# Attention phase: causal masking for the row maxima moved from TensorE to VectorE, with the mask constant, scratch tile and start-up wait it needs

A Trainium2 kernel in raw Bass, reviewed for correctness before it was run.

## The reference

~~~python
import numpy as np
import jax
import jax.numpy as jnp
def _softmax(x, axis=-1):
    return jax.nn.softmax(x, axis=axis)
def _gelu(x):
    return jax.nn.gelu(x, approximate=True)
def _silu(x):
    return jax.nn.silu(x)
def _sigmoid(x):
    return jax.nn.sigmoid(x)
def _layernorm(x, axis=-1, eps=1e-05):
    m = jnp.mean(x, axis=axis, keepdims=True)
    v = jnp.var(x, axis=axis, keepdims=True)
    return (x - m) / jnp.sqrt(v + eps)
def _scatter_add(tgt, idx, src, axis=0):
    return tgt.at[idx].add(src)
def _segment_sum(src, seg, n):
    return jax.ops.segment_sum(src, seg, n)
kernel_name = 'mk_seq_postln_d1_jaxref_r4_b9217c'
def setup_inputs(seed: int=0):
    np.random.seed(seed)
    _w = jnp.asarray
    def _L0_attn_setup():
        import jax, jax.numpy as jnp
        import numpy as np
        B, S, D = (2, 512, 1024)
        NH, NKV = (32, 8)
        HD = D // NH
        NREP = NH // NKV
        SCALE = HD ** (-0.5)
        key = jax.random.key(seed)
        kx, kq, kk, kv, ko = jax.random.split(key, 5)
        s = 0.02
        return {'x': jax.random.normal(kx, (B, S, D), dtype=jnp.float32), 'wq': jax.random.normal(kq, (D, NH * HD), dtype=jnp.float32) * s, 'wk': jax.random.normal(kk, (D, NKV * HD), dtype=jnp.float32) * s, 'wv': jax.random.normal(kv, (D, NKV * HD), dtype=jnp.float32) * s, 'wo': jax.random.normal(ko, (NH * HD, D), dtype=jnp.float32) * s}
    _L0_attn_in = _L0_attn_setup()
    def _L0_ffn_setup():
        import jax, jax.numpy as jnp
        import numpy as np
        B, S, IN, OUT = (4, 512, 1024, 1024)
        E, K, R = (8, 2, 16)
        CAP_FACTOR = 3.0
        ALPHA = 1.0 / R
        LN_EPS = 1e-05
        key = jax.random.key(seed)
        ks = jax.random.split(key, 6)
        return {'x': jax.random.normal(ks[0], (B, S, IN), dtype=jnp.float32), 'weight': jax.random.normal(ks[1], (OUT, IN), dtype=jnp.float32) * 0.02, 'lora_A': jax.random.normal(ks[2], (E, IN, R), dtype=jnp.float32) / np.sqrt(R), 'lora_B': jax.random.normal(ks[3], (E, R, OUT), dtype=jnp.float32) * 0.02, 'gw1': jax.random.normal(ks[4], (4 * E, IN), dtype=jnp.float32) * 0.02, 'gb1': jnp.zeros((4 * E,), dtype=jnp.float32), 'ln_gamma': jnp.ones((4 * E,), dtype=jnp.float32), 'ln_beta': jnp.zeros((4 * E,), dtype=jnp.float32), 'gw2': jax.random.normal(ks[5], (E, 4 * E), dtype=jnp.float32) * 0.02, 'gb2': jnp.zeros((E,), dtype=jnp.float32)}
    _L0_ffn_in = _L0_ffn_setup()
    _d = {'L0_attn_x': _L0_attn_in['x'], 'L0_attn_wq': _L0_attn_in['wq'], 'L0_attn_wk': _L0_attn_in['wk'], 'L0_attn_wv': _L0_attn_in['wv'], 'L0_attn_wo': _L0_attn_in['wo'], 'L0_ffn_weight': _L0_ffn_in['weight'], 'L0_ffn_lora_A': _L0_ffn_in['lora_A'], 'L0_ffn_lora_B': _L0_ffn_in['lora_B'], 'L0_ffn_gw1': _L0_ffn_in['gw1'], 'L0_ffn_gb1': _L0_ffn_in['gb1'], 'L0_ffn_ln_gamma': _L0_ffn_in['ln_gamma'], 'L0_ffn_ln_beta': _L0_ffn_in['ln_beta'], 'L0_ffn_gw2': _L0_ffn_in['gw2'], 'L0_ffn_gb2': _L0_ffn_in['gb2']}
    _x0 = _d['L0_attn_x']
    _d['L0_attn_x'] = jax.random.normal(jax.random.fold_in(jax.random.key(seed), 1), (2, 2048, 1024), dtype=_x0.dtype)
    del _x0
    return _d
def reference(L0_attn_x, L0_attn_wq, L0_attn_wk, L0_attn_wv, L0_attn_wo, L0_ffn_weight, L0_ffn_lora_A, L0_ffn_lora_B, L0_ffn_gw1, L0_ffn_gb1, L0_ffn_ln_gamma, L0_ffn_ln_beta, L0_ffn_gw2, L0_ffn_gb2):
    def _L0_attn_ref(x, wq, wk, wv, wo):
        import jax, jax.numpy as jnp
        import numpy as np
        B, S, D = (2, 512, 1024)
        NH, NKV = (32, 8)
        HD = D // NH
        NREP = NH // NKV
        SCALE = HD ** (-0.5)
        b, s, _ = x.shape
        q = (x @ wq).reshape(b, s, NH, HD)
        k = (x @ wk).reshape(b, s, NKV, HD)
        v = (x @ wv).reshape(b, s, NKV, HD)
        k = jnp.repeat(k, NREP, axis=2)
        v = jnp.repeat(v, NREP, axis=2)
        scores = jnp.einsum('bihd,bjhd->bhij', q, k) * SCALE
        causal = jnp.tril(jnp.ones((s, s), dtype=bool))
        scores = jnp.where(causal, scores, jnp.finfo(scores.dtype).min)
        attn = jax.nn.softmax(scores, axis=-1)
        out = jnp.einsum('bhij,bjhd->bihd', attn, v)
        out = out.reshape(b, s, NH * HD)
        return out @ wo
    def _L0_ffn_ref(x, weight, lora_A, lora_B, gw1, gb1, ln_gamma, ln_beta, gw2, gb2):
        import jax, jax.numpy as jnp
        import numpy as np
        B, S, IN, OUT = (4, 512, 1024, 1024)
        E, K, R = (8, 2, 16)
        CAP_FACTOR = 3.0
        ALPHA = 1.0 / R
        LN_EPS = 1e-05
        orig_shape = x.shape
        xf = x.reshape(-1, orig_shape[-1])
        N = xf.shape[0]
        capacity = int(CAP_FACTOR * N / E)
        h = xf @ gw1.T + gb1
        mu = jnp.mean(h, axis=-1, keepdims=True)
        var = jnp.mean((h - mu) ** 2, axis=-1, keepdims=True)
        h = (h - mu) * jax.lax.rsqrt(var + LN_EPS) * ln_gamma + ln_beta
        h = jax.nn.relu(h)
        gates = h @ gw2.T + gb2
        top_v, top_i = jax.lax.top_k(gates, K)
        top_g = jax.nn.softmax(top_v, axis=-1)
        onehot = (top_i[..., None] == jnp.arange(E)).astype(xf.dtype)
        counts = onehot.sum(axis=0)
        allowed = (counts <= capacity).astype(xf.dtype)
        w = jnp.einsum('nke,nk,ke->ne', onehot, top_g, allowed)
        main = xf @ weight.T
        tmp = jnp.einsum('ni,eir->enr', xf, lora_A)
        tmp = tmp * w.T[:, :, None]
        lora = jnp.einsum('enr,ero->no', tmp, lora_B) * ALPHA
        out = main + lora
        return out.reshape(*orig_shape[:-1], weight.shape[0])
    x = L0_attn_x
    x = _layernorm(x + _L0_attn_ref(x, L0_attn_wq, L0_attn_wk, L0_attn_wv, L0_attn_wo), axis=-1)
    x = _layernorm(x + _L0_ffn_ref(x, L0_ffn_weight, L0_ffn_lora_A, L0_ffn_lora_B, L0_ffn_gw1, L0_ffn_gb1, L0_ffn_ln_gamma, L0_ffn_ln_beta, L0_ffn_gw2, L0_ffn_gb2), axis=-1)
    return x
_drawn_inputs = setup_inputs
def setup_inputs(seed=0):
    import zlib
    import numpy as np
    out = dict(_drawn_inputs(seed))
    spreads = {'L0_ffn_gb1': (0.0, 0.8),
     'L0_ffn_ln_gamma': (1.0, 0.6),
     'L0_ffn_ln_beta': (0.0, 0.8),
     'L0_ffn_gb2': (0.0, 0.369)}
    factors = {'L0_attn_wq': 5.303,
     'L0_attn_wk': 5.276,
     'L0_ffn_lora_A': 3.626,
     'L0_ffn_lora_B': 3.624,
     'L0_ffn_gw1': 4.077,
     'L0_ffn_gw2': 4.125}
    for name, (base, spread) in spreads.items():
        noise = np.random.default_rng([zlib.crc32(name.encode()), seed]).standard_normal(out[name].shape)
        drawn = base * np.exp(spread * noise) if base else spread * noise
        out[name] = jnp.asarray(drawn.astype(out[name].dtype))
    for name, factor in factors.items():
        out[name] = (out[name] * factor).astype(out[name].dtype)
    return out
~~~

## The kernel before

This version passed the check below.

Parts that the change does not touch are left out, as marked.

~~~python
import concourse.bass as bass
from concourse import mybir
from contextlib import ExitStack
import numpy as np
F32 = mybir.dt.float32
F32R = mybir.dt.float32r
BF16 = mybir.dt.bfloat16
I32 = mybir.dt.int32
U32 = mybir.dt.uint32
ALU = mybir.AluOpType
ACT = mybir.ActivationFunctionType
AX = mybir.AxisListType
P = 128
BANK = 512
B, S, D = 2, 2048, 1024
N = B * S
NH, NKV, HD = 32, 8, 32
REP = NH // NKV
KC = D // P
SCALE = HD ** -0.5
NEG = -1e30
E, R, TOPK = 8, 16, 2
GH = 4 * E
CAPACITY = int(3.0 * N / E)
LN_EPS = 1e-5
def make_identity(pool, ident, sem):
    pool.memset(ident[:, :], 0.0).then_inc(sem, 1)
    pool.wait_ge(sem, 1)
    pool.affine_select(out=ident[:, :], in_=ident[:, :], compare_op=ALU.not_equal, fill=1.0,
                       base=0, pattern=[[-1, P]], channel_multiplier=1).then_inc(sem, 1)
# ... lines 31 to 34 left out
def project_qkv(nc, sem, x, wq, wk, wv, q_hi, q_lo, k_hi, k_lo, v_d):
    TT = 512
    NT = N // TT
    SUB = TT // P
    KV = NKV * HD
    WC = D + 2 * KV
    QG, KG, VG = D // P, KV // P, SUB
    G = QG + KG + VG
    GB = 4
    TB = 4
    T_AT = 4
# ... lines 46 to 48 left out
    with ctx:
        sb = lambda name, shape, dt: ctx.enter_context(nc.sbuf_tensor(name, shape, dt))
# ... lines 51 to 60 left out
        tp = [ctx.enter_context(nc.psum_tensor(f"p1_tp{i}", [P, BANK], F32)) for i in range(TB)]
        acc = [ctx.enter_context(nc.psum_tensor(f"p1_acc{i}", [P, BANK], F32)) for i in range(GB)]
# ... lines 63 to 74 left out
        HALF = (QG + KG) // 2 * 32 + VG // 2 * 16
# ... lines 76 to 79 left out
        @block.gpsimd
        def _(pool):
            make_identity(pool, ident, ident_done)
        @block.sync
        def _(sp):
            def load_x(t):
                sp.dma_start(x_raw[:, :, :], x_t[t, :, :, :]).then_inc(x_in, 16)
            def load_w(k):
# ... lines 88 to 92 left out
                sp.dma_start(w_raw[:, k % 2, D + KV:WC], wv[rows, :]).then_inc(w_in[k % 2], 16)
            def tile(t, load=True):
                for g in range(G):
                    sp.wait_ge(evacuated, t * G + g + 1)
# ... lines 97 to 120 left out
            tile(NT - 3)
            tile(NT - 2, load=False)
            tile(NT - 1, load=False)
            for i in range(2):
                sp.wait_ge(stored[i], NT * HALF)
        @block.tensor
        def _(pe):
# ... lines 128 to 136 left out
            def product(t, par, g, k):
                xh, xl, bank = xT_hi[par], xT_lo[par], acc[(par * G + g) % GB]
                if g < QG + KG:
                    cols = slice(g * P, (g + 1) * P)
                    return matmul3(pe, bank[:, :], w_hi[:, k, cols], w_lo[:, k, cols],
                                   xh[:, k, :], xl[:, k, :], k == 0, k == KC - 1)
                rows = slice((g - QG - KG) * P, (g - QG - KG + 1) * P)
                return matmul3(pe, bank[:, 0:KV], xh[:, k, rows], xl[:, k, rows],
                               w_hi[:, k, D + KV:WC], w_lo[:, k, D + KV:WC], k == 0, k == KC - 1)
            def tile(t, par, begin=0, last=False):
                pe.wait_ge(xT_lo_done, (t + 1) * KC)
                for g in range(begin, G):
# ... lines 149 to 167 left out
            with pe.Fori(0, NT // 2 - 1) as i:
                tile(2 * i + 1, 1)
                tile(2 * i + 2, 0)
            tile(NT - 1, 1, last=True)
        @block.scalar
        def _(act):
            def split_x(t, par, k):
                act.wait_ge(transposed, t * KC + k + 1)
                act.activation(xT_hi[par][:, k, :], tp[k % TB][:, :], ACT.Copy).then_inc(xT_hi_done, 1)
            def tile(t, par, last=False):
                for g in range(G):
                    if g < QG + KG:
# ... lines 180 to 190 left out
            with act.Fori(0, NT // 2 - 1) as i:
                tile(2 * i + 1, 1)
                tile(2 * i + 2, 0)
            tile(NT - 1, 1, last=True)
        @block.vector
        def _(dve):
            def split_x(t, par, k):
                dve.wait_ge(xT_hi_done, t * KC + k + 1)
                dve.tensor_tensor(xT_lo[par][:, k, :], tp[k % TB][:, :], xT_hi[par][:, k, :].bitcast(F32),
                                  ALU.subtract).then_inc(xT_lo_done, 1)
            def tile(t, par, last=False):
                for g in range(G):
                    bank = acc[(par * G + g) % GB]
                    if g < QG + KG:
                        dve.wait_ge(out_hi_done, t * (QG + KG) + g + 1)
                        dve.tensor_tensor(out_lo[:, g % 2, :], bank[:, :], out_hi[:, g % 2, :].bitcast(F32),
                                          ALU.subtract).then_inc(evacuated, 1)
                    else:
                        dve.wait_ge(stored[g % 2], stored_before(t, g))
                        dve.wait_ge(group_done, t * G + g + 1)
                        dve.tensor_copy(v_out[:, g % 2, :], bank[:, 0:KV]).then_inc(evacuated, 1)
                    if T_AT <= g < T_AT + KC and not last:
                        split_x(t + 1, 1 - par, g - T_AT)
# ... lines 214 to 219 left out
            with dve.Fori(0, NT // 2 - 1) as i:
                tile(2 * i + 1, 1)
                tile(2 * i + 2, 0)
            tile(NT - 1, 1, last=True)
def attend(nc, sem, q_hi, q_lo, k_hi, k_lo, v_d, aT_d, den_d):
    NG = B * NKV
    CQ = 256
    NC = S // CQ
    CK = 512
    NK = S // CK
    SUB = CK // P
    NT = S // P
    ROWS = 3 * HD
    STEPS = [(c, t) for c in range(NC) for t in range(2 * c + 2)]
    NS = len(STEPS)
    FIRST_STEP = [STEPS.index((c, 0)) for c in range(NC)] + [NS]
    MOST = 5
    SLOTS = []
    for c in range(NC):
        n = 2 * c + 2
        parts = -(-n // MOST)
        cuts = [FIRST_STEP[c] + (n * i + parts - 1) // parts for i in range(parts + 1)]
        SLOTS += [(c, list(range(a, b))) for a, b in zip(cuts, cuts[1:])]
    NSL = len(SLOTS)
    SLOT_OF = {s: sl for sl, (_, steps) in enumerate(SLOTS) for s in steps}
    PB = 18
    assert NS % PB == 0
    def offset(s):
        c, t = STEPS[s]
        return P if t == 2 * c + 1 else 0
    POOLED = [2 * c - 1 if c > 1 else 0 for c in range(NC)]
    POOL_CHUNKS = [sum(m > 0 for m in POOLED[:c]) for c in range(NC + 1)]
    ADDS_BEFORE = [sum(max(0, m - 1) for m in POOLED[:c]) for c in range(NC + 1)]
    NADD = ADDS_BEFORE[NC]
    def adds_through(s):
        c, t = STEPS[s]
        return ADDS_BEFORE[c] + max(1, t)
    def pooled(s):
        c, t = STEPS[s]
        return t < POOLED[c]
    TLAG = 4
    def key_tiles(c, sub, j):
        return SUB if j < c else sub + 1
    units = [[("score", c, h, sub, j) for sub in range(SUB) for j in range(c + 1)
              for h in range(0, REP, SUB // key_tiles(c, sub, j))] for c in range(NK)]
    ITEMS = []
    for c in range(NK):
        ITEMS += units[c][:TLAG] + ([("maxrow", c - 1)] if c else []) + units[c][TLAG:]
    ITEMS.append(("maxrow", NK - 1))
    NI = len(ITEMS)
    def item_heads(i):
        return SUB // key_tiles(*(ITEMS[i][k] for k in (1, 3, 4)))
    def item_keys(i):
        return P * key_tiles(*(ITEMS[i][k] for k in (1, 3, 4)))
    def item_width(i):
        return CK if ITEMS[i][0] == "maxrow" else item_heads(i) * item_keys(i)
    def items_read(i):
        return sum(item[0] == "score" for item in ITEMS[:i + 1])
    NR = items_read(NI - 1)
    AHEAD = NI // 2
    ROW_AT = [ITEMS.index(("maxrow", c)) for c in range(NK)]
    FIRST_AHEAD = ROW_AT[0] + 1
    def place(marks):
        out = [[] for _ in range(NS)]
        for (s0, i0), (s1, i1) in zip(marks, marks[1:]):
            for i in range(i0, i1):
                out[s0 + (i - i0) * (s1 - s0) // (i1 - i0)].append((i // NI, i % NI))
        return out
    STEADY = place([(0, AHEAD), (NS, NI + AHEAD)])
    OPENING = place([(0, FIRST_AHEAD)] + [(FIRST_STEP[2 * c] - 2, ROW_AT[c] + 1) for c in range(1, NK)]
                    + [(NS, NI + AHEAD)])
    CLOSING = [[(ahead, i) for ahead, i in items if not ahead] for items in STEADY]
    QM = 3
    bank_of = lambda i: i % QM
    bank_user = lambda i: i - QM if i >= QM else max(x for x in range(NI) if x % QM == i) - NI
    def row_steps(placed):
        return [(s, ahead, ITEMS[i][1]) for s, items in enumerate(placed) for ahead, i in items
                if ITEMS[i][0] == "maxrow"]
    def at_least(engine, semaphore, value):
        if not isinstance(value, int) or value > 0:
            engine.wait_ge(semaphore, value)
    ctx = ExitStack()
    with ctx:
        sb = lambda name, shape, dt: ctx.enter_context(nc.sbuf_tensor(name, shape, dt))
        ps = lambda name, shape: ctx.enter_context(nc.psum_tensor(name, shape, F32))
        ident = sb("p2_ident", [P, P], F32)
        ident_bf = sb("p2_ident_bf", [P, P], BF16)
        mask_q = sb("p2_mask_q", [P, P], BF16)
        mask_k = sb("p2_mask_k", [P, P], BF16)
        ones = sb("p2_ones", [P, HD], F32)
        q_st = [sb(f"p2_q_st{i}", [P, NK, REP, CK], F32R) for i in range(2)]
        k_st = [sb(f"p2_k_st{i}", [P, S], F32R) for i in range(2)]
        v = [sb(f"p2_v{i}", [P, NT, HD], F32) for i in range(2)]
        probs = [sb(f"p2_probs{i}", [P, REP, CQ], F32) for i in range(PB)]
        psums = [sb(f"p2_psums{i}", [P, REP, CQ], F32) for i in range(2)]
        part_max = [sb(f"p2_part_max{c}", [P, REP, SUB, c + 1], F32) for c in range(NK)]
        row_max = [sb(f"p2_row_max{c}", [P, REP * SUB], F32) for c in range(NK)]
        neg_max = [sb(f"p2_neg_max{c}", [REP * SUB, P], F32R) for c in range(NK)]
        o_raw = [sb(f"p2_o_raw{i}", [P, 2 * CQ], F32) for i in range(2)]
        qm = [ps(f"p2_qm{i}", [P, BANK]) for i in range(QM)]
        km = [ps(f"p2_km{i}", [P, 2, BANK]) for i in range(2)]
        o_ps = ps("p2_o", [P, BANK])
        ident_done = sem("p2_ident_done")
        consts_done = sem("p2_consts_done")
        q_in = [[sem(f"p2_q_in{i}_{c}") for c in range(NK)] for i in range(2)]
        k_in = [[sem(f"p2_k_in{i}_{c}") for c in range(NK)] for i in range(2)]
        v_in = [sem(f"p2_v_in{i}") for i in range(2)]
        m_in = [[sem(f"p2_m_in{i}_{c}") for c in range(NK)] for i in range(2)]
        item_done = sem("p2_item_done")
        item_read = sem("p2_item_read")
        neg_done = sem("p2_neg_done")
        max_done = sem("p2_max_done")
# ... lines 332 to 337 left out
        o_stored = [sem(f"p2_o_stored{i}") for i in range(2)]
        held = sem("p2_held")
        block = ctx.enter_context(nc.Block())
        @block.sync
        def _(sp):
            def batch_head(n):
                b, g = (n >> (NKV.bit_length() - 1)) & (B - 1), n & (NKV - 1)
                return b, g
            def hold():
                sp.sem_inc(held, 1)
            def load_q(b, g, par, c):
                rows, cols = bass.ds(g * P, P), bass.ds(b * S + c * CK, CK)
                for at, src in ((0, q_hi), (HD, q_lo), (2 * HD, q_hi)):
                    sp.dma_start(q_st[par][at:at + HD, c, :, :].bitcast(F32),
                                 src[rows, cols].rearrange("(h d) t -> d h t", d=HD)).then_inc(q_in[par][c], 16)
            def load_k(b, g, par, c):
                rows, cols = bass.ds(g * HD, HD), bass.ds(b * S + c * CK, CK)
                for at, src in ((0, k_hi), (HD, k_hi), (2 * HD, k_lo)):
                    sp.dma_start(k_st[par][at:at + HD, c * CK:(c + 1) * CK].bitcast(F32), src[rows, cols]
                                 ).then_inc(k_in[par][c], 16)
            def load_v(b, g, par):
# ... lines 359 to 361 left out
            def send_max(m, par, c):
                sp.wait_ge(neg_done, m * NK + c + 1)
                hold()
                sp.dma_start(q_st[par][ROWS:ROWS + 1, c, :, :].bitcast(F32),
                             neg_max[c][:, :].bitcast(F32)).then_inc(m_in[par][c], 16)
            def store_o(n, b, g, c):
                sp.wait_ge(o_read, n * NC + c + 1)
                hold()
                cols = bass.ds(b * S + c * CQ, CQ)
                sp.dma_start(aT_d[bass.ds(g * P, P), cols], o_raw[c % 2][:, 0:CQ]).then_inc(o_stored[c % 2], 16)
                sp.dma_start(den_d[bass.ds(g * REP, REP), cols], o_raw[c % 2][0:P:HD, CQ:2 * CQ]
                             ).then_inc(o_stored[c % 2], 16)
            def group(n, par, placed, load=True, more=True):
                b, g = batch_head(n)
                b1, g1 = batch_head(n + 1)
# ... lines 377 to 387 left out
                for s, ahead, c in row_steps(placed):
                    events.append((s + 1.3, "next max" if ahead else "max", c))
                if started:
                    events.append((SLOTS[0][1][-1] + 0.8, "store o before", NC - 1))
                    if more:
                        events.append((SLOTS[0][1][-1] + 0.9, "load v", 0))
                for _, what, c in sorted(events):
                    if what == "load q":
                        sp.wait_ge(scored, n * NS + FIRST_STEP[2 * c + 2])
                        hold()
                        load_q(b2, g2, par, c)
                    elif what == "load k":
                        sp.wait_ge(scored, n * NS + FIRST_STEP[NC - 1] + SUB * (c + 1))
                        hold()
                        load_k(b2, g2, par, c)
                    elif what == "load v":
                        sp.wait_ge(slot_done, n * NSL)
                        hold()
                        load_v(b1, g1, 1 - par)
                    elif what == "store o":
                        store_o(n, b, g, c)
                    elif what == "store o before":
                        store_o(n - 1, *before, c)
                    elif what == "max":
                        send_max(n, par, c)
                    else:
                        send_max(n + 1, 1 - par, c)
            for g in range(2):
                for c in range(NK):
                    load_k(0, g, g, c)
                    load_q(0, g, g, c)
                load_v(0, g, g)
            for c in range(NK):
                if ROW_AT[c] < FIRST_AHEAD:
                    send_max(0, 0, c)
            group(0, 0, OPENING)
            with sp.Fori(0, NG // 2 - 2) as i:
                group(2 * i + 1, 1, STEADY)
                group(2 * i + 2, 0, STEADY)
            group(NG - 3, 1, STEADY)
            group(NG - 2, 0, STEADY, load=False)
            group(NG - 1, 1, CLOSING, load=False, more=False)
            store_o(NG - 1, B - 1, NKV - 1, NC - 1)
            for i in range(2):
                sp.wait_ge(o_stored[i], 32 * NG * NC // 2)
        @block.gpsimd
        def _(pool):
            make_identity(pool, ident, ident_done)
            pool.memset(ones[:, :], 1.0).then_inc(consts_done, 1)
            pool.memset(mask_q[:, :], 0.0).then_inc(ident_done, 1)
            pool.memset(mask_k[:, :], 0.0).then_inc(ident_done, 1)
            pool.wait_ge(ident_done, 4)
            pool.tensor_copy(ident_bf[:, :], ident[:, :]).then_inc(consts_done, 1)
            pool.affine_select(out=mask_q[:, :], in_=mask_q[:, :], compare_op=ALU.is_ge, fill=NEG,
                               base=0, pattern=[[-1, P]], channel_multiplier=1).then_inc(consts_done, 1)
            pool.affine_select(out=mask_k[:, :], in_=mask_k[:, :], compare_op=ALU.is_ge, fill=NEG,
                               base=0, pattern=[[1, P]], channel_multiplier=-1).then_inc(consts_done, 1)
            def group(n):
                for c in range(NC):
                    sums = psums[c % 2]
                    for t in range(1, POOLED[c]):
                        s = FIRST_STEP[c] + t
                        pool.wait_ge(exp_done, n * NS + s + 1)
                        if t == 1:
                            at_least(pool, chunk_done, n * POOL_CHUNKS[NC] + max(0, POOL_CHUNKS[c] - 1))
                            pool.tensor_tensor(sums[:, :, :], probs[(s - 1) % PB][:, :, :], probs[s % PB][:, :, :],
                                               ALU.add).then_inc(added, 1)
                        else:
                            pool.wait_ge(added, n * NADD + adds_through(s) - 1)
                            pool.tensor_tensor(sums[:, :, :], sums[:, :, :], probs[s % PB][:, :, :],
                                               ALU.add).then_inc(added, 1)
            group(0)
            with pool.Fori(0, NG // 2 - 1) as i:
                group(2 * i + 1)
                group(2 * i + 2)
            group(NG - 1)
        @block.tensor
        def _(pe):
            def item(m, par, i):
                user = bank_user(i)
                if ITEMS[user][0] == "maxrow":
                    at_least(pe, neg_done, (m if user >= 0 else m - 1) * NK + ITEMS[user][1] + 1)
                else:
                    at_least(pe, item_read, (m if user >= 0 else m - 1) * NR + items_read(user % NI))
                bank = qm[bank_of(i)]
                if ITEMS[i][0] == "maxrow":
                    c = ITEMS[i][1]
                    pe.wait_ge(max_done, m * NK + c + 1)
                    pe.transpose(bank[0:REP * SUB, 0:P], row_max[c][:, :], ident[:, :]).then_inc(item_done, 1)
                    return
                _, c, h, sub, j = ITEMS[i]
                if (h, sub, j) == (0, 0, 0):
                    pe.wait_ge(q_in[par][c], 48 * (m // 2 + 1) if isinstance(m, int) else q_loads(m, par))
                    pe.wait_ge(k_in[par][c], 48 * (m // 2 + 1) if isinstance(m, int) else q_loads(m, par))
                keys = item_keys(i)
                for x in range(item_heads(i)):
                    last = pe.matmul(bank[:, x * keys:(x + 1) * keys], q_st[par][0:ROWS, c, h + x, sub * P:(sub + 1) * P],
                                     k_st[par][0:ROWS, j * CK:j * CK + keys], start=True, stop=j < c)
                    if j == c:
                        last = pe.matmul(bank[:, (x + 1) * keys - P:(x + 1) * keys], ident_bf[:, :], mask_q[:, :],
                                         start=False, stop=True)
                last.then_inc(item_done, 1)
            def q_loads(m, par):
                return 24 * (m - par) + 48
            def scores(n, par, s):
                c, t = STEPS[s]
                at_least(pe, exp_done, n * NS + s - 1)
                if t == 0 and c % 2 == 0:
                    pe.wait_ge(m_in[par][c // 2], q_loads(n, par) // 3)
                keys, q0, pair = k_st[par][0:ROWS + 1, t * P:(t + 1) * P], (c % 2) * CQ, km[s % 2]
                if t == 2 * c + 1:
                    four = pair[:, 0, :].rearrange("p (h q) -> p h q", h=REP)
                    pe.matmul(four, keys, q_st[par][0:ROWS + 1, c // 2, :, q0 + P:q0 + CQ], start=True, stop=False)
                    last = pe.matmul(four, ident_bf[:, :], mask_k[:, :].unsqueeze(1).to_broadcast([P, REP, P]),
                                     start=False, stop=True)
                else:
                    for x in range(2):
                        two = pair[:, x, :].rearrange("p (h q) -> p h q", h=2)
                        last = pe.matmul(two, keys, q_st[par][0:ROWS + 1, c // 2, 2 * x:2 * x + 2, q0:q0 + CQ],
                                         start=True, stop=t < 2 * c)
                        if t == 2 * c:
                            last = pe.matmul(two[:, :, 0:P], ident_bf[:, :],
                                             mask_k[:, :].unsqueeze(1).to_broadcast([P, 2, P]), start=False, stop=True)
                last.then_inc(scored, 1)
            def weighted(lhs, rhs, at, o, first):
                for h in range(REP):
                    last = pe.matmul(o_ps[h * HD:(h + 1) * HD, at + o:at + CQ], lhs, rhs[:, h, o:CQ], start=first,
                                     stop=False, skip_group_check=True)
                return last
            def values(n, par, sl):
# ... lines 518 to 523 left out
                for s in steps:
                    t = STEPS[s][1]
                    last = weighted(v[par][:, t, :], probs[s % PB], 0, offset(s), t == 0)
                    if not pooled(s):
                        last = weighted(ones[:, :], probs[s % PB], CQ, offset(s), False)
                last.then_inc(slot_done, 1)
                if t == 2 * c + 1 and POOLED[c]:
                    pe.wait_ge(added, n * NADD + ADDS_BEFORE[c + 1])
                    weighted(ones[:, :], psums[c % 2], CQ, 0, False).then_inc(chunk_done, 1)
            def group(n, par, placed):
                for sl, (_, steps) in enumerate(SLOTS):
# ... lines 535 to 542 left out
            pe.wait_ge(ident_done, 2)
            pe.wait_ge(consts_done, 6)
            for i in range(FIRST_AHEAD):
                item(0, 0, i)
# ... lines 547 to 553 left out
        def _(act):
            def output(n, c):
                if POOLED[c]:
                    act.wait_ge(chunk_done, n * POOL_CHUNKS[NC] + POOL_CHUNKS[c + 1])
                else:
                    act.wait_ge(slot_done, n * NSL + SLOT_OF[FIRST_STEP[c + 1] - 1] + 1)
                at_least(act, o_stored[c % 2], 16 * NC * n + 32 * (c // 2))
                act.activation(o_raw[c % 2][:, :], o_ps[:, :], ACT.Copy).then_inc(o_read, 1)
            def negate(m, i):
                c = ITEMS[i][1]
                act.wait_ge(item_done, m * NI + i + 1)
                act.activation(neg_max[c][:, :], qm[bank_of(i)][0:REP * SUB, 0:P], ACT.Copy, scale=-1.0
                               ).then_inc(neg_done, 1)
            def exps(n, s):
                u = s - PB
                at_least(act, slot_done, (n if u >= 0 else n - 1) * NSL + SLOT_OF[u % NS] + 1)
                if pooled(u % NS):
                    at_least(act, added, (n if u >= 0 else n - 1) * NADD + adds_through(u % NS))
                act.wait_ge(scored, n * NS + s + 1)
                if offset(s):
                    act.activation(probs[s % PB][:, :, P:CQ], km[s % 2][:, 0, :].rearrange("p (h q) -> p h q", h=REP),
                                   ACT.Exp, scale=SCALE).then_inc(exp_done, 1)
                else:
                    act.activation(probs[s % PB][:, :, :].rearrange("p h q -> p (h q)"),
                                   km[s % 2][:, :, :].rearrange("p a b -> p (a b)"),
                                   ACT.Exp, scale=SCALE).then_inc(exp_done, 1)
            def group(n, placed):
                started = not (isinstance(n, int) and n == 0)
                for sl, (_, steps) in enumerate(SLOTS):
                    for s in steps:
                        exps(n, s)
                        for ahead, i in placed[s]:
                            if ITEMS[i][0] == "maxrow":
                                negate(n + ahead, i)
                    if sl > 0:
                        c, done = SLOTS[sl - 1]
                        if done[-1] + 1 == FIRST_STEP[c + 1]:
                            output(n, c)
                    elif started:
                        output(n - 1, NC - 1)
            for i in range(FIRST_AHEAD):
                if ITEMS[i][0] == "maxrow":
                    negate(0, i)
            group(0, OPENING)
            with act.Fori(0, NG // 2 - 1) as i:
                group(2 * i + 1, STEADY)
                group(2 * i + 2, STEADY)
            group(NG - 1, CLOSING)
            output(NG - 1, NC - 1)
        @block.vector
        def _(dve):
            def item(m, i):
                if ITEMS[i][0] == "maxrow":
                    return
                _, c, h, sub, j = ITEMS[i]
                heads = item_heads(i)
                dve.wait_ge(item_done, m * NI + i + 1)
                dve.reduce_max(part_max[c][:, h:h + heads, sub, j], qm[bank_of(i)][:, 0:item_width(i)].rearrange(
                    "p (h k) -> p h k", h=heads), AX.X).then_inc(item_read, 1)
                if (h + heads, sub, j) == (REP, SUB - 1, c):
                    dve.wait_ge(item_read, m * NR + items_read(i))
                    dve.reduce_max(row_max[c][:, :], part_max[c][:, :, :, :].rearrange("p h s j -> p (h s) j"), AX.X).then_inc(max_done, 1)
            def group(n, placed):
                for items in placed:
                    for ahead, i in items:
                        item(n + ahead, i)
            for i in range(2):
                dve.memset(k_st[i][ROWS:ROWS + 1, :].bitcast(F32), 1.0).then_inc(consts_done, 1)
            for i in range(FIRST_AHEAD):
                item(0, i)
            group(0, OPENING)
            with dve.Fori(0, NG // 2 - 1) as i:
                group(2 * i + 1, STEADY)
                group(2 * i + 2, STEADY)
            group(NG - 1, CLOSING)
class Chain:
    def __init__(self, engine, semaphore, held):
        self.engine, self.semaphore, self.held, self.base, self.n = engine, semaphore, held, 0, 0
    def start(self, base):
        self.base, self.n = base, 0
    def link(self, instruction):
        self.n += 1
        instruction.then_inc(self.semaphore, 1)
        self.engine.wait_ge(self.semaphore, self.base + self.n)
    def hold(self):
        self.engine.sem_inc(self.held, 1)
def moments(dve, chain, rows, width, stats, mean_var):
    parts = max(1, width // BANK)
    for i in range(parts):
        ins = dve.bn_stats(stats[:, i, :], rows[:, i * (width // parts):(i + 1) * (width // parts)])
        if i == parts - 1:
            chain.link(ins)
    chain.hold()
    chain.link(dve.bn_aggr(mean_var, stats[:, 0:parts, :]))
def project_and_gate(nc, sem, keep, x, aT_d, wo, weight, lora_A, gw1, gb1, gamma, beta, gw2, gb2, den_d, rec_d, u_d):
    ER = E * R
    AG = ER + GH
    NT = N // P
    HALF = D // 2
# ... lines 653 to 659 left out
    with ctx:
        sb = lambda name, shape, dt=F32: ctx.enter_context(nc.sbuf_tensor(name, shape, dt))
        ps = lambda name, shape: ctx.enter_context(nc.psum_tensor(name, shape, F32))
# ... lines 663 to 683 left out
        RB = len(raw)
# ... lines 685 to 733 left out
        LOOPS = (NT - 2) // 2
        @block.sync
        def _(sp):
# ... lines 737 to 758 left out
            for n in range(2 * KC):
                if n >= RB:
                    sp.wait_ge(w_lo_done, 2 * (n - RB + 1))
                src = wo if n < KC else weight
                sp.dma_start(raw[n % RB][:, :], src[(n % KC) * P:(n % KC + 1) * P, :]).then_inc(raw_in[n % RB], 16)
                if n == RB - 1:
# ... lines 765 to 794 left out
        @block.gpsimd
        def _(pool):
            make_identity(pool, ident, ident_done)
            pool.memset(ones_row[:, :], 1.0).then_inc(pool_const, 1)
            pool.memset(eps[:, :], LN_EPS).then_inc(pool_const, 1)
            pool.iota(experts_i[:, :], pattern=[[1, E]], base=0, channel_multiplier=0).then_inc(pool_const, 1)
        @block.tensor
        def _(pe):
# ... lines 803 to 934 left out
        def _(dve):
# ... lines 936 to 946 left out
            def step(t, par):
# ... lines 948 to 953 left out
                if a_ok:
                    dve.wait_ge(x_in[par], 16 * (t // 2 + 1) if isinstance(t, int) else 8 * (t - par) + 16)
                    if not isinstance(t, int) or t >= 2:
                        dve.wait_ge(u_stored[par], 16 * (t // 2) if isinstance(t, int) else 8 * (t - par))
                    dve.wait_ge(wo_done, t + 1)
                    dve.tensor_tensor(y[par][:, :], at_ps[:, :, :].rearrange("p a b -> p (a b)"),
                                      x_in_sb[par][:, :], ALU.add).then_inc(sum_done, 1)
                    dve.wait_ge(sum_done, t + 1)
                    moments(dve, chain, y[par], D, stats, mean_var[:, :])
# ... lines 963 to 967 left out
                if c_ok:
                    dve.wait_ge(gates_ps_done, t - 1)
                    dve.tensor_tensor(gates[:, :], sm_ps[:, P:P + E], gb2_b, ALU.add).then_inc(gates_done, 1)
                    dve.wait_ge(gates_done, t - 1)
                    chain.hold()
# ... lines 973 to 981 left out
                if b_ok:
                    dve.wait_ge(mm_done, t)
                    dve.tensor_tensor(y[1 - par][:, :], mm_ps[:, :, :].rearrange("p a b -> p (a b)"),
                                      y[1 - par][:, :], ALU.add).then_inc(u_done, 1)
                    h = hid[1 - par]
                    dve.wait_ge(ag_done, t)
                    dve.wait_ge(low_done, t)
                    dve.tensor_tensor(h[:, :], ag_ps[:, ER:AG], gb1_b, ALU.add).then_inc(h_done, 1)
                    dve.wait_ge(h_done, t)
                    moments(dve, chain, h, GH, g_stats, g_mean_var[:, :])
# ... lines 992 to 997 left out
                    chain.link(dve.tensor_tensor(h[:, :], h[:, :], beta_b, ALU.add))
                    dve.tensor_scalar(h[:, :], h[:, :], 0.0, None, ALU.max).then_inc(hid_done, 1)
                if a_ok:
                    dve.wait_ge(yT_hi_done, t + 1)
# ... lines 1002 to 1005 left out
            LINKS = 3 + 4 + 6
# ... lines 1007 to 1052 left out
def mix_experts(nc, sem, keep, u_d, lora_B, out):
    ER = E * R
    NT = N // P
    HALF = D // 2
    NB = 4
# ... lines 1058 to 1064 left out
    with ctx:
        sb = lambda name, shape, dt=F32: ctx.enter_context(nc.sbuf_tensor(name, shape, dt))
# ... lines 1067 to 1086 left out
        tr = [ctx.enter_context(nc.psum_tensor(f"p4_tr{i}", [P, BANK], F32)) for i in range(2)]
        lo = [ctx.enter_context(nc.psum_tensor(f"p4_lo{i}", [P, 2, BANK], F32)) for i in range(2)]
# ... lines 1089 to 1099 left out
        BODY = 2 * NB
        LEAD = 2
# ... lines 1102 to 1104 left out
        def _(sp):
            def load(t, k):
                sp.dma_start(u[k][:, :], u_t[bass.ds(t, 1), :, :].rearrange("o p d -> (o p) d")).then_inc(u_in[k], 16)
            def one(t, k, more=True):
                sp.wait_ge(res_done, t + 1)
                sp.dma_start(out_t[bass.ds(t, 1), :, :].rearrange("o p d -> (o p) d"), res[k % NB][:, :]
# ... lines 1111 to 1123 left out
        @block.gpsimd
        def _(pool):
            make_identity(pool, ident, ident_done)
            pool.memset(ones[:, :], 1.0).then_inc(pool_const, 1)
            pool.memset(eps[:, :], LN_EPS).then_inc(pool_const, 1)
        @block.tensor
        def _(pe):
# ... lines 1131 to 1199 left out
        def _(dve):
            chain = Chain(dve, chain_sem, held_sem)
            flat = onehot[:, :, :, :].rearrange("p t k e -> p (t k e)").rearrange("p (t s) -> p s t", t=NT)
            dve.reduce_sum(counts[:, :], flat, AX.X).then_inc(part_done, 1)
            dve.wait_ge(exp_done, 1)
            chain.link(dve.tensor_scalar(den[:, :], exp_d[:, :], 1.0, None, ALU.add))
# ... lines 1206 to 1222 left out
            def tile(t, k):
# ... lines 1224 to 1226 left out
                dve.tensor_tensor(u[k][:, :], lo[k % 2][:, :, :].rearrange("p a b -> p (a b)"), u[k][:, :],
                                  ALU.add).then_inc(z_done, 1)
                dve.wait_ge(z_done, t + 1)
                moments(dve, chain, u[k], D, stats[b], mean_var[b][:, :])
# ... lines 1231 to 1238 left out
            LINKS = 3
# ... lines 1240 to 1261 left out
def build(nc, x, wq, wk, wv, wo, weight, lora_A, lora_B, gw1, gb1, gamma, beta, gw2, gb2, out):
    dram = lambda name, shape: nc.dram_tensor(name, shape, F32, kind="Internal").ap()
# ... lines 1264 to 1269 left out
    with ExitStack() as ctx:
        sem = lambda name: ctx.enter_context(nc.semaphore(name))
        project_qkv(nc, sem, x, wq, wk, wv, q_hi, q_lo, k_hi, k_lo, v_d)
        attend(nc, sem, q_hi, q_lo, k_hi, k_lo, v_d, aT_d, den_d)
        keep = (ctx.enter_context(nc.sbuf_tensor("low", [P, N // P, E * R], F32)),
                ctx.enter_context(nc.sbuf_tensor("diff", [P, N // P], F32)),
                ctx.enter_context(nc.sbuf_tensor("onehot", [P, N // P, TOPK, E], F32)))
        project_and_gate(nc, sem, keep, x, aT_d, wo, weight, lora_A, gw1, gb1, gamma, beta, gw2, gb2, den_d, rec_d, u_d)
        mix_experts(nc, sem, keep, u_d, lora_B, out)
_INS = ["L0_attn_x", "L0_attn_wq", "L0_attn_wk", "L0_attn_wv", "L0_attn_wo", "L0_ffn_weight", "L0_ffn_lora_A",
        "L0_ffn_lora_B", "L0_ffn_gw1", "L0_ffn_gb1", "L0_ffn_ln_gamma", "L0_ffn_ln_beta", "L0_ffn_gw2", "L0_ffn_gb2"]
_OUT = ((B, S, D), "float32")
def kernel(**inputs):
# ... lines 1283 to 1287 left out
    for name in _INS:
        a = _np.ascontiguousarray(inputs[name])
        arrays[f"in_{name}"] = a
        args.append(nc.dram_tensor(f"in_{name}", a.shape, mybir.dt.from_np(a.dtype), kind="ExternalInput").ap())
    args.append(nc.dram_tensor("out", _OUT[0], mybir.dt.from_np(_np.dtype(_OUT[1])), kind="ExternalOutput").ap())
# ... lines 1293 to 1295 left out
~~~

## The change

The row-max pass of `attend` used a second TensorE matmul, `ident_bf` times `mask_q`, to add the causal mask to each diagonal score block. This version drops those matmuls and lets VectorE add the mask while it reduces, with one `tensor_tensor_reduce` per head (add, then max) that writes straight into `part_max`. `mask_q` becomes a 512-column fp32 tile, zero except for a triangular last 128 columns, so one constant serves every diagonal width. Blocks below the diagonal keep the plain `reduce_max`.

~~~diff
--- before.py
+++ after.py
@@ -257,8 +257,9 @@
     def pooled(s):
         c, t = STEPS[s]
         return t < POOLED[c]
     TLAG = 4
+    LOWEST = -3e38
     def key_tiles(c, sub, j):
         return SUB if j < c else sub + 1
     units = [[("score", c, h, sub, j) for sub in range(SUB) for j in range(c + 1)
               for h in range(0, REP, SUB // key_tiles(c, sub, j))] for c in range(NK)]
@@ -303,9 +304,10 @@
         sb = lambda name, shape, dt: ctx.enter_context(nc.sbuf_tensor(name, shape, dt))
         ps = lambda name, shape: ctx.enter_context(nc.psum_tensor(name, shape, F32))
         ident = sb("p2_ident", [P, P], F32)
         ident_bf = sb("p2_ident_bf", [P, P], BF16)
-        mask_q = sb("p2_mask_q", [P, P], BF16)
+        mask_q = sb("p2_mask_q", [P, CK], F32)
+        masked = sb("p2_masked", [P, CK], F32)
         mask_k = sb("p2_mask_k", [P, P], BF16)
         ones = sb("p2_ones", [P, HD], F32)
         q_st = [sb(f"p2_q_st{i}", [P, NK, REP, CK], F32R) for i in range(2)]
         k_st = [sb(f"p2_k_st{i}", [P, S], F32R) for i in range(2)]
@@ -437,9 +439,9 @@
             pool.memset(mask_q[:, :], 0.0).then_inc(ident_done, 1)
             pool.memset(mask_k[:, :], 0.0).then_inc(ident_done, 1)
             pool.wait_ge(ident_done, 4)
             pool.tensor_copy(ident_bf[:, :], ident[:, :]).then_inc(consts_done, 1)
-            pool.affine_select(out=mask_q[:, :], in_=mask_q[:, :], compare_op=ALU.is_ge, fill=NEG,
+            pool.affine_select(out=mask_q[:, CK - P:CK], in_=mask_q[:, CK - P:CK], compare_op=ALU.is_ge, fill=NEG,
                                base=0, pattern=[[-1, P]], channel_multiplier=1).then_inc(consts_done, 1)
             pool.affine_select(out=mask_k[:, :], in_=mask_k[:, :], compare_op=ALU.is_ge, fill=NEG,
                                base=0, pattern=[[1, P]], channel_multiplier=-1).then_inc(consts_done, 1)
             def group(n):
@@ -481,12 +483,9 @@
                     pe.wait_ge(k_in[par][c], 48 * (m // 2 + 1) if isinstance(m, int) else q_loads(m, par))
                 keys = item_keys(i)
                 for x in range(item_heads(i)):
                     last = pe.matmul(bank[:, x * keys:(x + 1) * keys], q_st[par][0:ROWS, c, h + x, sub * P:(sub + 1) * P],
-                                     k_st[par][0:ROWS, j * CK:j * CK + keys], start=True, stop=j < c)
-                    if j == c:
-                        last = pe.matmul(bank[:, (x + 1) * keys - P:(x + 1) * keys], ident_bf[:, :], mask_q[:, :],
-                                         start=False, stop=True)
+                                     k_st[par][0:ROWS, j * CK:j * CK + keys], start=True, stop=True)
                 last.then_inc(item_done, 1)
             def q_loads(m, par):
                 return 24 * (m - par) + 48
             def scores(n, par, s):
@@ -601,23 +600,34 @@
             group(NG - 1, CLOSING)
             output(NG - 1, NC - 1)
         @block.vector
         def _(dve):
+            def hold():
+                dve.sem_inc(held, 1)
             def item(m, i):
                 if ITEMS[i][0] == "maxrow":
                     return
                 _, c, h, sub, j = ITEMS[i]
                 heads = item_heads(i)
                 dve.wait_ge(item_done, m * NI + i + 1)
-                dve.reduce_max(part_max[c][:, h:h + heads, sub, j], qm[bank_of(i)][:, 0:item_width(i)].rearrange(
-                    "p (h k) -> p h k", h=heads), AX.X).then_inc(item_read, 1)
+                if j < c:
+                    dve.reduce_max(part_max[c][:, h:h + 1, sub, j], qm[bank_of(i)][:, :], AX.X).then_inc(item_read, 1)
+                else:
+                    hold()
+                    keys = item_keys(i)
+                    for x in range(heads):
+                        last = dve.tensor_tensor_reduce(
+                            masked[:, 0:keys], qm[bank_of(i)][:, x * keys:(x + 1) * keys], mask_q[:, CK - keys:CK],
+                            1.0, LOWEST, ALU.add, ALU.max, part_max[c][:, h + x, sub, j:j + 1])
+                    last.then_inc(item_read, 1)
                 if (h + heads, sub, j) == (REP, SUB - 1, c):
                     dve.wait_ge(item_read, m * NR + items_read(i))
                     dve.reduce_max(row_max[c][:, :], part_max[c][:, :, :, :].rearrange("p h s j -> p (h s) j"), AX.X).then_inc(max_done, 1)
             def group(n, placed):
                 for items in placed:
                     for ahead, i in items:
                         item(n + ahead, i)
+            dve.wait_ge(consts_done, 4)
             for i in range(2):
                 dve.memset(k_st[i][ROWS:ROWS + 1, :].bitcast(F32), 1.0).then_inc(consts_done, 1)
             for i in range(FIRST_AHEAD):
                 item(0, i)
~~~

## The check

The check is the build for the chip, then a run in the instruction-level simulator with its race detector on. The run must end, and the outputs must be finite and agree with the reference within bounds. The ways it can end:

A. it passes
B. a data race: two accesses to the same memory (SBUF, PSUM or DRAM) that nothing orders, a PSUM bank conflict among them
C. a semaphore race: a wait that different increments can meet, or an increment or clear that is not ordered with a wait and can change what the wait sees
D. deadlock or hang: instructions wait on each other for ever, whether the build finds the cycle, the simulator stops, or the run times out
E. NaN or inf turns up in an output or on the way
F. wrong values: finite, but they differ from the reference by more than the check allows
G. a read of memory that was never written or still holds another tile's data, or an access out of bounds
H. the build refuses the kernel: no space, an operand or instruction that the hardware rules do not allow, or a check of the builder such as low-precision accumulation
I. the chip stops the program with an error

## The review, before the run

**Scratch `masked` (least trusted).** Every diagonal reduction writes `masked[:, 0:keys]`. At `sub == 0`, four heads give four back-to-back VectorE writes of the same 128 columns, with no semaphore between them. Consecutive items are not separated either: `dve.wait_ge(item_done, ...)` only implies that VectorE finished item i-3, through PE's wait on `item_read`.

Nothing ever reads `masked`, so the only hazard is write-after-write on one in-order engine. Elsewhere the visible code waits for same-engine read-after-write (`Chain.link`, `sum_done`). `moments` relies on in-order completion: only the last `bn_stats` carries an increment, yet `bn_aggr` reads both halves. By that same rule these writes land in order. A detector that also wants a semaphore for same-engine write-after-write would object here.

**`mask_q`: Pool writes, VectorE reads.** The memset covers all 512 columns. `pool.wait_ge(ident_done, 4)` orders it before the in-place `affine_select` on `CK - P:CK`. VectorE now runs `dve.wait_ge(consts_done, 4)` first. Pool gives exactly four increments (`ones`, `ident_bf`, `mask_q`, `mask_k`). VectorE's own two come after that wait, so only Pool can meet it. PE's `wait_ge(consts_done, 6)` still needs all six. Pool waits on nothing from VectorE here, so no cycle forms.

**PSUM banks `qm`.** The PE item signals `item_done` on its last matmul. VectorE waits for it, then `hold()`, then reads. `hold()` is a sequencer instruction after the wait, the same idiom as before `bn_aggr`. `item_read` is raised once per item, on the last head's reduction, so NR = 140 per group still holds. PE reuses a bank only after `item_read` for its earlier user, or `neg_done` for a maxrow. No bank is overwritten early.

**`part_max` and `row_max`.** The `row_max` reduction still waits for `item_read` to reach `m * NR + items_read(i)`. That covers the last accumulator write and, in order, all earlier ones. The next group's writes follow PE's maxrow item, which waited on `max_done`.

**`held`.** It is now raised by both SP and VectorE, but no wait in `attend` uses it. VectorE adds 11 × 4 × 16 = 704 and SP a few hundred. `item_done` already reaches 144 × 16 = 2304, so the range is not new.

**Shapes.** For `j < c`, `item_heads` is 4 // 4 = 1, so `h:h + 1` and the full 512-column bank match the old width. For `j == c`, keys are 128, 256, 384 or 512. `heads * keys` never exceeds 512 (4×128, 2×256, 1×384, 1×512). `mask_q[:, CK - keys:CK]` puts the triangle over the last 128 keys, where the removed matmul put it. The accumulator slice `[:, h + x, sub, j:j + 1]` is [P, 1].

**Operands.** There is one PSUM input and one SBUF input, all fp32 and all starting at partition 0. The Trainium skill's PSUM page allows VectorE at most one PSUM tensor input, and this keeps to that. The call is positional: scale 1.0, starting value `LOWEST`, add, max, accumulator. A different argument meaning would break the build or the values.

**Numerics.** Masked scores become about -1e30, as before. Every row keeps its diagonal key, so the maximum is a real score. `LOWEST` = -3e38 is finite in fp32 and below -1e30.

**PE.** Single matmuls with `start=True, stop=True` write disjoint columns, one increment per item. `ident_bf` is still needed for `mask_k`.

**Space.** The change adds 3840 bytes per partition. The phase totals 180,224 bytes, against roughly 208 KiB usable.

The write-after-write on `masked` and the exact contract of `tensor_tensor_reduce` stay open. Both look deliberate and consistent with in-order execution.

Chances: A 66%, B 15%, C 2%, D 2%, E 1%, F 5%, G 1%, H 7%, I 1%.

Forecast: A

## The result

The version failed with a data race.

~~~text
RaceCondition: Single-core race (core 0)
WRITE(p2_masked) without proper synchronization with prior op WRITE(p2_masked) which is DVE instruction #187, but this WRITE is only synchronized with DVE instructions through #186.
Prior Instruction I-11450 : DVE TENSOR_TENSOR_REDUCE_ADD_MAX out=[dt.float32@p2_masked_set:[[512, 128], [1, 128]], dt.float32@p2_part_max0_set:[[16, 128], [1, 1]]] in=[dt.float32@p2_qm0_set:[[512, 128], [1, 128]], dt.float32@p2_mask_q_set+384:[[512, 128], [1, 128]], -300000000000000000000000000000000000000, 1] isa_opcode=174 verify=True op_name=TENSOR_TENSOR_REDUCE_ADD_MAX rd1_en=True subdim=0 shape=CustomDveShape.TTSS imm2=0.0 row=1 perf_max=0 stateful=False 
Current Instruction I-11451 : DVE TENSOR_TENSOR_REDUCE_ADD_MAX out=[dt.float32@p2_masked_set:[[512, 128], [1, 128]], dt.float32@p2_part_max0_set+4:[[16, 128], [1, 1]]] in=[dt.float32@p2_qm0_set+128:[[512, 128], [1, 128]], dt.float32@p2_mask_q_set+384:[[512, 128], [1, 128]], -300000000000000000000000000000000000000, 1] isa_opcode=174 verify=True op_name=TENSOR_TENSOR_REDUCE_ADD_MAX rd1_en=True subdim=0 shape=CustomDveShape.TTSS imm2=0.0 row=1 perf_max=0 stateful=False 
~~~

## The repair

A later version passed the same check. Against the failing version:

~~~diff
--- before.py
+++ after.py
@@ -300,19 +300,18 @@
         if not isinstance(value, int) or value > 0:
             engine.wait_ge(semaphore, value)
     ctx = ExitStack()
     with ctx:
         sb = lambda name, shape, dt: ctx.enter_context(nc.sbuf_tensor(name, shape, dt))
         ps = lambda name, shape: ctx.enter_context(nc.psum_tensor(name, shape, F32))
         ident = sb("p2_ident", [P, P], F32)
         ident_bf = sb("p2_ident_bf", [P, P], BF16)
         mask_q = sb("p2_mask_q", [P, CK], F32)
-        masked = sb("p2_masked", [P, CK], F32)
         mask_k = sb("p2_mask_k", [P, P], BF16)
         ones = sb("p2_ones", [P, HD], F32)
         q_st = [sb(f"p2_q_st{i}", [P, NK, REP, CK], F32R) for i in range(2)]
         k_st = [sb(f"p2_k_st{i}", [P, S], F32R) for i in range(2)]
         v = [sb(f"p2_v{i}", [P, NT, HD], F32) for i in range(2)]
         probs = [sb(f"p2_probs{i}", [P, REP, CQ], F32) for i in range(PB)]
         psums = [sb(f"p2_psums{i}", [P, REP, CQ], F32) for i in range(2)]
         part_max = [sb(f"p2_part_max{c}", [P, REP, SUB, c + 1], F32) for c in range(NK)]
         row_max = [sb(f"p2_row_max{c}", [P, REP * SUB], F32) for c in range(NK)]
@@ -609,21 +608,21 @@
                 _, c, h, sub, j = ITEMS[i]
                 heads = item_heads(i)
                 dve.wait_ge(item_done, m * NI + i + 1)
                 if j < c:
                     dve.reduce_max(part_max[c][:, h:h + 1, sub, j], qm[bank_of(i)][:, :], AX.X).then_inc(item_read, 1)
                 else:
                     hold()
                     keys = item_keys(i)
                     for x in range(heads):
+                        part = qm[bank_of(i)][:, x * keys:(x + 1) * keys]
                         last = dve.tensor_tensor_reduce(
-                            masked[:, 0:keys], qm[bank_of(i)][:, x * keys:(x + 1) * keys], mask_q[:, CK - keys:CK],
-                            1.0, LOWEST, ALU.add, ALU.max, part_max[c][:, h + x, sub, j:j + 1])
+                            part, part, mask_q[:, CK - keys:CK], 1.0, LOWEST, ALU.add, ALU.max, part_max[c][:, h + x, sub, j:j + 1])
                     last.then_inc(item_read, 1)
                 if (h + heads, sub, j) == (REP, SUB - 1, c):
                     dve.wait_ge(item_read, m * NR + items_read(i))
                     dve.reduce_max(row_max[c][:, :], part_max[c][:, :, :, :].rearrange("p h s j -> p (h s) j"), AX.X).then_inc(max_done, 1)
             def group(n, placed):
                 for items in placed:
                     for ahead, i in items:
                         item(n + ahead, i)
             dve.wait_ge(consts_done, 4)
~~~

## Which parts matter

Each of these was run through the same check:

- only the part of the repair at lines 618 to 620 (from `last = dve.tensor_tensor_reduce(`) of the failing version: passed the check

## Why

**The fault.** The change gave VectorE one scratch tile, `masked = sb("p2_masked", [P, CK], F32)`. It is the output of every diagonal reduction:

`masked[:, 0:keys], qm[bank_of(i)][:, x * keys:(x + 1) * keys], mask_q[:, CK - keys:CK],`

The loop `for x in range(heads):` issues these with no wait between them. Only the last one increments a semaphore: `last.then_inc(item_read, 1)`.

**How the message arises.**
- For chunk 0, `sub == 0`, `key_tiles` gives 1, so `item_heads` is 4 // 1 = 4 and `item_keys` is 128.
- Four reductions therefore write the same `masked[:, 0:128]` one after another.
- The two printed instructions are `x == 0` and `x == 1` of ITEMS index 0. The first reads `p2_qm0` at 0 and accumulates into `p2_part_max0` at 0.
- The second reads `p2_qm0` at +128 and accumulates at +4, which is the head stride of `[P, REP, SUB, 1]`.
- Their bank columns and accumulator addresses differ; of what they write, only `p2_masked` coincides.
- VectorE's last wait came before both. The second write is therefore known to follow instructions through #186, while the first write is #187. The detector does not take VectorE's program order as ordering between these two writes.

**The same hazard between items.** Waits between the heads of one item would not have been enough. Item i waits on `item_done`. PE sends that after waiting for `item_read` of the bank's previous user, and with `QM = 3` that is normally item i-3. Within a group, a diagonal item's write to `masked` is thus not ordered after the writes of items i-1 and i-2 where those are diagonal too. This is read from the code. The run stopped at the first pair.

**The repair.** The output becomes `part`, the same PSUM slice that the reduction reads.
- Within an item the heads use disjoint columns `x * keys:(x + 1) * keys`, so no two reductions write the same bytes.
- Consecutive items use different banks.
- When a bank returns, the order runs through existing semaphores: VectorE raises `item_read`, PE waits for it before its matmuls, PE raises `item_done`, and VectorE waits for that.
- PE's next matmul uses `start=True`, so the masked scores left in the bank are overwritten.
- The output is fp32, a 4-byte dtype, as the PSUM write rule asks.

This cures the race the tool reported: the shared destination is gone and every reuse of the new one is ordered by semaphores already present.

**What decides and what does not matter.** The changed call alone (lines 618 to 620) passed the check. Deleting the `masked` allocation is therefore cleanup, which frees 2048 bytes per partition. The wider `mask_q`, the `consts_done` wait, `hold()` and the simplified PE matmul stayed and passed.

**Not settled.** Whether a semaphore wait before every diagonal reduction would also have passed is not run. What `hold()` contributes is not shown.

## On a chip

Probably only the checker objects: no instruction reads `masked`, so the order of its writes cannot change a result, and the real results go to separate `part_max` addresses. This rests on the code; no chip run is shown.

## The review in hindsight

The review named the right place as least trusted, counted the four back-to-back writes of the same 128 columns, and even found the missing order between neighbouring items. It then gave B 15% and chose A.

The wrong step is: "By that same rule these writes land in order." The rule came from `moments`, where only the last `bn_stats` carries an increment. That precedent shows less than was taken from it. The `bn_stats` calls write disjoint slices `stats[:, i, :]`, and `chain.link(ins)` waits before `bn_aggr` reads them. It shows that an increment on a later instruction, once waited for, covers the earlier ones. It says nothing about two writes of the same bytes with no wait at all.

The question to ask was whether any code in the passing version, TensorE's accumulating matmuls aside, wrote the same bytes twice on one engine without a wait. These places do not: `make_identity` waits between its `memset` and its `affine_select`, Pool waits on `added` before each in-place add to `psums`, and `moments` waits after `bn_aggr` before `stats` can be reused.

The remark that nothing reads `masked` is true, but it bears on the values and not on a race check.

## What to carry to other kernels

When a fused instruction has a full-size output that nobody needs, treat that throwaway tile as a real buffer. Here two unsynchronised VectorE writes to it failed the race check although both were on one engine and nothing read it. Follow its reuse both inside the loop and from one item to the next. One cure is to send the output to bytes whose reuse existing semaphores already order, such as the operand being consumed, provided that nothing needs that operand afterwards and the output obeys the write rules of its memory. An increment on the last of several instructions covers the earlier ones only for something that waits on it, directly or through another engine's wait and increment.
